# Chunked grouped state-space mixer with convolution, gating and group normalisation

A Trainium2 kernel in raw Bass, and a series of changes to it. Each change is traced through the code, then its result is given.

After a prologue, `mixer` runs eight groups of eight head pairs on five engine queues; group 0 is emitted once, and `Fori(1, G)` repeats the body for the others. The tensor engine projects weight tiles into banks 0 and 1 as split products, then forms scores, transposes, chunk states and outputs in the other banks. The scalar engine evacuates taps and evaluates tanh, exponentials and squares; the vector engine convolves, gates, carries the state and combines; the pool engine forms low weight parts, decayed inputs, gated products and sums of squares. The last half pair, the normalisation and the output projection of a group run inside the next group, or after the loop for the last. Each `did` raises a named semaphore, and each `need` waits for group times per-group count plus an index, so these counts, with the order of each queue, protect the shared buffers.

## The inputs

The reference program's inputs, by name, type and shape:

~~~text
L0_attn_input_states: float32 [1, 1024, 512]
L0_attn_in_proj_w: float32 [18560, 512]
L0_attn_conv_w: float32 [10240, 1, 4]
L0_attn_conv_b: float32 [10240]
L0_attn_dt_bias: float32 [128]
L0_attn_A_log: float32 [128]
L0_attn_D: float32 [128]
L0_attn_norm_w: float32 [8192]
L0_attn_out_w: float32 [512, 8192]
L0_ffn_W_base: float32 [512, 512]
L0_ffn_b_base: float32 [512]
L0_ffn_W_router: float32 [8, 512]
L0_ffn_A: float32 [8, 16, 512]
L0_ffn_B: float32 [8, 512, 16]
~~~

## The kernel

This version passes the check below. Parts that the changes do not touch are left out, as marked.

~~~python
from contextlib import ExitStack
import concourse.bass as bass
from concourse import mybir
ALU = mybir.AluOpType
ACT = mybir.ActivationFunctionType
F32 = mybir.dt.float32
F32R = mybir.dt.float32r
U32 = mybir.dt.uint32
AX = mybir.AxisListType
P = 128
L = 1024
HID = 512
KT = HID // P
H, HP, N, G, K = 128, 64, 128, 8, 4
INTER = H * HP
CS = 128
NC = L // CS
HALF = L // 2
CH = HALF // CS
GH = H // G
NP = INTER // G // P
NT = 2 + 2 * NP
AHEAD = 3
EPS = 1e-5
E_, R_ = 8, 16
LORA_SCALE = 2.0
def split_terms(hi, lo, xhi, xlo):
    return ((hi, xhi), (hi, xlo), (lo, xhi))
def prologue(nc, d, xnh, xnl):
    with ExitStack() as ctx:
        def sb(name, shape, dt=F32):
            return ctx.enter_context(nc.sbuf_tensor(name, shape, dt))
        def sem(name):
            return ctx.enter_context(nc.semaphore(name))
        ps = ctx.enter_context(nc.psum_tensor("pro_ps", [P, 8, 512], F32))
# ... lines 36 to 43 left out
        RA = E_ * R_ + E_
# ... lines 45 to 80 left out
        FX, FD, FR, FT, FH, FF = 0, 8, 10, 18, 24, 26
        def bank(f):
            return ps[:, f % 8, :]
        def lo_part(dve, m):
            dve.wait_ge(s_xh, m + 1)
            dve.tensor_tensor(xnl[:, :, m * P:(m + 1) * P], bank(FX + m).rearrange("p (k t) -> p k t", k=KT),
                              xnh[:, :, m * P:(m + 1) * P], ALU.subtract).then_inc(s_xl, 1)
        @block.sync
        def _(sp):
# ... lines 90 to 96 left out
            sp.dma_start(bt[:, :], d["bt"]).then_inc(s_bt, 16)
            sp.dma_start(bb[:, :], d["bb"].broadcast_to([P, HID])).then_inc(s_bt, 16)
            sp.wait_ge(s_da, 4)
            sp.dma_start(d["hl"][0], chi[:, :].bitcast(F32)).then_inc(s_st, 16)
# ... lines 101 to 105 left out
            sp.dma_start(d["sT"].rearrange("g p a -> p g a"),
                         sT[:, :, :, :, :].rearrange("p g a c h -> p g (a c h)")).then_inc(s_st, 16)
            for m in range(NC):
                sp.wait_ge(s_f2, m + 1)
# ... lines 110 to 190 left out
            def hi(n, dst, src, loaded):
                act.wait_ge(loaded, 16)
                act.copy(dst[:, :], src[:, :]).then_inc(s_hi, 1)
# ... lines 194 to 228 left out
        def _(dve):
            chain = [0]
            def link(ins):
                chain[0] += 1
                ins.then_inc(s_dv, 1)
                dve.wait_ge(s_dv, chain[0])
# ... lines 235 to 239 left out
            dve.wait_ge(s_stat, 2 * NC)
            dve.tensor_scalar(ve[:, :], mv[:, :, 1], EPS, None, ALU.add).then_inc(s_ve, 1)
            dve.wait_ge(s_rstd, 1)
            for m in range(NC):
                dve.tensor_scalar(xin[:, m, :], xin[:, m, :], mv[:, m, 0:1], rstd[:, m:m + 1],
                                  ALU.subtract, ALU.mult).then_inc(s_xn, 1)
                if m:
                    lo_part(dve, m - 1)
# ... lines 248 to 269 left out
            def route(ins):
                nr[0] += 1
                ins.then_inc(s_rt, 1)
                dve.wait_ge(s_rt, nr[0])
            def per_token(x):
                return x.broadcast_to([P, NC, E_])
# ... lines 276 to 296 left out
            link(dve.reciprocal(rr[:, :], d1[:, :]))
            dve.tensor_tensor(lnw[:, :], lnw[:, :], u[:, :], ALU.mult).then_inc(s_stat, 1)
            dve.wait_ge(s_stat, 2 * NC + 1)
            dve.tensor_tensor(rr[:, :], rr[:, :], lnw[:, :], ALU.mult).then_inc(s_stat, 1)
            dve.wait_ge(s_stat, 2 * NC + 2)
            dve.scalar_tensor_tensor(dt[:, :], v[:, :], 0.0, rr[:, :], ALU.max, ALU.add).then_inc(s_stat, 1)
# ... lines 303 to 321 left out
            for m in range(NC):
# ... lines 323 to 327 left out
                dve.scalar_tensor_tensor(ff[:, m % 2, :], th[:, m % 2, :], 1.0, ff[:, m % 2, :],
                                         ALU.add, ALU.mult).then_inc(s_f2, 1)
def mixer(nc, d, xnh, xnl):
    with ExitStack() as ctx:
        def sb(name, shape, dt=F32):
            return ctx.enter_context(nc.sbuf_tensor(name, shape, dt))
        per = {}
        def sem(name, per_group=0):
            s = ctx.enter_context(nc.semaphore(name))
            per[name] = per_group
            return s, name
        ps = ctx.enter_context(nc.psum_tensor("ps", [P, 8, 512], F32))
# ... lines 340 to 398 left out
        def need(eng, event, g, k, back=0):
            s, name = event
            n = per[name]
            k -= back * n
            if isinstance(g, int):
                if g * n + k > 0:
                    eng.wait_ge(s, g * n + k)
            elif n + k > 0:
                eng.wait_ge(s, g * n + k)
        def did(ins, event):
            ins.then_inc(event[0], 1)
        def sl(h):
            return slice(h * HALF, (h + 1) * HALF)
        def bank(b):
            return ps[:, b, :]
        def chunk(c):
            return slice(c * CS, (c + 1) * CS)
        SPREAD = {(0, 0): 0, (0, 1): 1, (0, "E"): 2, (1, 0): 3, (1, 1): 4, (1, "E"): 5}
        OUT_BANKS = (2, 3, 6, 7)
        def spread_bank(p, h, a):
            return 4 + (6 * p + SPREAD[h, a]) % 2
        block = ctx.enter_context(nc.Block())
        @block.sync
        def _(sp):
            def load_w(g, n):
                need(sp, w_lo, g, n - 1)
                sp.dma_start(wraw[:, n % 2, :], d["wt"][g * NT + n]).then_inc(wraw_in[n % 2][0], 16)
            def group(g):
                need(sp, conv, g, 0)
                sp.dma_start(cpar[:, :, :], d["cpar"][g]).then_inc(cpar_in[0], 16)
                load_w(g, 3)
                load_w(g, 4)
                need(sp, y_done, g, 0)
                sp.dma_start(sT[:, :, :, :], d["sT"][g].rearrange("p (a c h) -> p a c h", a=3, c=NC))\
                    .then_inc(sc_in[0], 16)
                sp.dma_start(cdec[:, :, :], d["cdec"][:, bass.ds(g * GH, GH)].unsqueeze(0)
                             .broadcast_to([P, NC, GH])).then_inc(sc_in[0], 16)
                for s in range(2):
                    sp.dma_start(cg[s * GH:(s + 1) * GH, :].bitcast(F32), d["hl"][s, bass.ds(g * GH, GH), :])\
                        .then_inc(sc_in[0], 16)
                sp.dma_start(dn[:, :, :], d["dn"][g]).then_inc(dn_in[0], 16)
                load_w(g, 5)
                need(sp, out_made, g, 0)
                sp.dma_start(ow[:, :, :], d["owt"][g]).then_inc(ow_in[0], 16)
                for n in range(6, NT + AHEAD):
                    load_w(g, n)
# ... lines 445 to 449 left out
            for m in range(NC):
# ... lines 451 to 453 left out
                if m >= 2:
                    sp.wait_ge(fin_add[0], m - 1)
                sp.dma_start(xc[:, 0, sl(m % 2)], d["g2"][m]).then_inc(fin_in[m % 2][0], 16)
                sp.dma_start(xc[:, 1, sl(m % 2)], d["x"][m]).then_inc(fin_in[m % 2][0], 16)
                if m >= 1:
                    sp.wait_ge(fin_add[0], m)
# ... lines 460 to 465 left out
        def _(pool):
            pool.memset(ident[:, :], 0.0).then_inc(const[0], 1)
            pool.memset(tri[:, :], 1.0).then_inc(const[0], 1)
            pool.memset(ones[:, :], 1.0).then_inc(const[0], 1)
            pool.memset(mhalf[:, :], -0.5).then_inc(const[0], 1)
            pool.memset(raw[:, 0:K - 1], 0.0).then_inc(const[0], 1)
            pool.memset(prev[:, 0, :], 0.0).then_inc(const[0], 1)
            pool.memset(oacc[:, :, :], 0.0).then_inc(const[0], 1)
            pool.wait_ge(const[0], 7)
            pool.affine_select(out=ident[:, :], in_=ident[:, :], compare_op=ALU.not_equal, fill=1.0, base=0,
                               pattern=[[-1, P]], channel_multiplier=1).then_inc(const[0], 1)
            pool.affine_select(out=tri[:, :], in_=tri[:, :], compare_op=ALU.is_ge, fill=0.0, base=0,
                               pattern=[[1, P]], channel_multiplier=-1).then_inc(const[0], 1)
            pool.wait_ge(const[0], 9)
            pick = xdl[:, 0:GH]
            pool.tensor_tensor(pick, ident[:, 0:GH], ident[:, GH:2 * GH], ALU.add).then_inc(const[0], 1)
            pool.memset(cg[:, :].bitcast(F32), 0.0).then_inc(const[0], 1)
            pool.wait_ge(const[0], 11)
            pool.tensor_copy(one_head[:, :], pick).then_inc(const[0], 1)
            pool.tensor_copy(two_heads[:, :, :].rearrange("p n (a q) -> p (n a) q", a=2),
                             pick.unsqueeze(2).broadcast_to([P, GH, HP])).then_inc(const[0], 1)
            def low(g, n):
                need(pool, w_hi, g, n + 1)
                did(pool.tensor_tensor(wl[:, n % 3, :], wraw[:, n % 2, :], wh[:, n % 3, :], ALU.subtract), w_lo)
            def xdl_(g, p, h):
                need(pool, xdt_done, g, 2 * p + h + 1)
                need(pool, chunk_states, g, 2 * p + h - 1)
                did(pool.tensor_tensor(xdl[:, sl(h)].rearrange("p (c a q) -> p c a q", c=CH, a=2),
                                       xdt[:, sl(h)].rearrange("p (c a q) -> p c a q", c=CH, a=2),
                                       sT[:, 2, h * CH:(h + 1) * CH, 2 * p:2 * p + 2].unsqueeze(3)
                                       .broadcast_to([P, CH, 2, HP]), ALU.mult), xdl_done)
            def gate(g, p, h, back=0):
                need(pool, y_done, g, 2 * p + h + 1, back)
                need(pool, z_done, g, 2 * p + h + 1, back)
                if p == 0 and h == 0:
                    need(pool, out_made, g, 0)
                did(pool.tensor_tensor(gT[:, p, sl(h)], y[:, h, :], zb[:, p % 2, sl(h)], ALU.mult), gated)
            def add_sq(g, p, h, back=0):
                need(pool, squared, g, 2 * p + h + 1, back)
                if p == 0:
                    need(pool, var_made, g, 0)
                    i = pool.tensor_tensor(sqa[:, sl(h)], sqb[:, h, :], ones[:, :].broadcast_to([P, HALF]), ALU.mult)
                else:
                    need(pool, sq_added, g, 2 * p + h - 1, back)
                    i = pool.tensor_tensor(sqa[:, sl(h)], sqa[:, sl(h)], sqb[:, h, :], ALU.add)
                did(i, sq_added)
            def norm(g, back):
                need(pool, var_out, g, 1, back)
                need(pool, out_added, g, 0, back)
                did(pool.tensor_tensor(rs[:, :], varS[:, :], mhalf[:, :], ALU.pow), rs_made)
            def group(g, first):
                if first:
                    for n in range(AHEAD):
                        low(g, n)
                else:
                    gate(g, NP - 1, 1, 1)
                if not first:
                    add_sq(g, NP - 1, 0, 1)
                    add_sq(g, NP - 1, 1, 1)
                low(g, 3)
                low(g, 4)
                if not first:
                    norm(g, 1)
                low(g, 5)
                need(pool, sc_in, g, 64)
                for p in range(NP):
                    xdl_(g, p, 0)
                    if p:
                        gate(g, p - 1, 1)
                    if 6 + 2 * p < NT + AHEAD:
                        low(g, 6 + 2 * p)
                    xdl_(g, p, 1)
                    if p:
                        add_sq(g, p - 1, 0)
                        add_sq(g, p - 1, 1)
                    if 7 + 2 * p < NT + AHEAD:
                        low(g, 7 + 2 * p)
                    gate(g, p, 0)
            group(0, True)
            with pool.Fori(1, G) as g:
                group(g, False)
            gate(G, NP - 1, 1, 1)
            add_sq(G, NP - 1, 0, 1)
            add_sq(G, NP - 1, 1, 1)
            norm(G, 1)
            for m in range(NC):
                pool.wait_ge(fin_mul[0], m + 1)
                if m >= 2:
                    pool.wait_ge(fin_st[m % 2][0], 16 * (m // 2))
                pool.tensor_tensor(lm[:, m % 2, :], lm[:, 2 + m % 2, :], xc[:, 1, sl(m % 2)], ALU.add)\
                    .then_inc(fin_add[0], 1)
        @block.tensor
        def _(pe):
            def project(g, n, h):
                need(pe, w_hi, g, n + 1)
                need(pe, w_lo, g, n + 1)
                if n == 0 or (n >= 4 and n % 2 == 0):
                    need(pe, z_done, g, n - 4 + h + 1 if n else h - 1)
                else:
                    t = {1: 0, 2: 1}.get(n, 2 + (n - 3) // 2)
                    need(pe, tap_out, g, 2 * t + h + 1)
                i = 0
                for k in range(KT):
                    for wt, xt in split_terms(wh, wl, xnh, xnl):
                        mm = pe.matmul(bank(h), wt[:, n % 3, k * P:(k + 1) * P], xt[:, k, sl(h)],
                                       start=i == 0, stop=i == 3 * KT - 1)
                        i += 1
                did(mm, projected)
            def variance(g, back):
                need(pe, sq_added, g, 2 * NP, back)
                need(pe, lag, g, 4 * NP, back)
                for m in range(NC):
                    mm = pe.matmul(bank(4)[:, m:m + 1], sqa[:, chunk(m)], ones[:, :], start=True, stop=True)
                did(mm, var_made)
            def output(g, m, back):
                if m == 0:
                    need(pe, gated, g, 2 * NP, back)
                    need(pe, ow_scaled, g, NP, back)
                if m < 4:
                    event, k = ((xdt_done, 2 * NP), (state_step, 13 * NP), (y_sum, 2 * NP), (inter_scaled, 2 * NP))[m]
                    need(pe, event, g, k, back)
                else:
                    need(pe, out_added, g, m - 3, back)
                for p in range(NP):
                    mm = pe.matmul(bank(OUT_BANKS[m % 4]), gT[:, p, chunk(m)], ow[:, p, :],
                                   start=p == 0, stop=p == NP - 1)
                did(mm, out_made)
            def score(g, h):
                if h == 0:
                    need(pe, x_done, g, 2)
                need(pe, out_added, g, -NC + 5 + h)
                for c in range(CH):
                    cc = chunk(h * CH + c)
                    mm = pe.matmul(bank(2 + h)[:, chunk(c)], xdt[:, cc], ct[:, cc], start=True, stop=True)
                did(mm, scores)
            def turn_b(g, h):
                need(pe, out_added, g, -NC + 7 + h)
                for c in range(CH):
                    mm = pe.transpose(bank(6 + h)[:, chunk(c)], xdt[:, chunk(h * CH + c)], ident[:, :])
                did(mm, b_turned)
            def turn_x(g, p, h):
                need(pe, x_done, g, 3 + p)
                if (p, h) == (0, 0):
                    need(pe, s_out, g, 1)
                else:
                    need(pe, xdt_done, g, 2 * p + h)
                for c in range(CH):
                    mm = pe.transpose(bank(2)[:, chunk(c)], xc[:, p % 2, chunk(h * CH + c)], ident[:, :])
                did(mm, x_turned)
            def spread_(g, p, h, a):
                k = SPREAD[h, a]
                event, n = ((lag, 4 * p), (e_done, 2 * p), (lag, 4 * p + 1), (lag, 4 * p + 2),
                            (e_done, 2 * p + 1), (lag, 4 * p + 3))[k]
                need(pe, event, g, n)
                if p == 0 and k == 0:
                    need(pe, var_out, g, 0)
                    need(pe, sc_in, g, 64)
                sel = two_heads[:, p, :] if a == "E" else \
                    one_head[:, 2 * p + a:2 * p + a + 1].broadcast_to([P, P])
                out = bank(spread_bank(p, h, a))
                did(pe.matmul(out, sel, cg[:, sl(h)], start=True, stop=True), spread)
            def states(g, p, h):
                need(pe, xdl_done, g, 2 * p + h + 1)
                if (p, h) == (0, 0):
                    need(pe, s_out, g, 2)
                    need(pe, b_out, g, 2)
                else:
                    need(pe, state_step, g, 13 * p + 7 * h)
                for c in range(CH - h):
                    cc = chunk(h * CH + c)
                    mm = pe.matmul(bank(3)[:, chunk(c)], btok[:, cc], xdl[:, cc], start=True, stop=True)
                did(mm, chunk_states)
            def intra(g, p, h, back=0):
                need(pe, m_done, g, 4 * p + 2 * h + 2, back)
                if (p, h) == (0, 0):
                    need(pe, b_out, g, 2)
                else:
                    need(pe, y_sum, g, 2 * p + h, back)
                for c in range(CH):
                    for a in range(2):
                        mm = pe.matmul(bank(6)[a * HP:(a + 1) * HP, chunk(c)],
                                       xdt[:, (h * CH + c) * CS + a * HP:(h * CH + c) * CS + (a + 1) * HP],
                                       lm[:, 2 * h + a, chunk(c)], start=True, stop=True)
                did(mm, y_intra)
            def inter(g, p, h, back=0):
                need(pe, state_step, g, 13 * p + (13 if h else 5), back)
                if (p, h) != (0, 0):
                    need(pe, inter_scaled, g, 2 * p + h, back)
                for c in range(CH):
                    cc = h * CH + c
                    mm = pe.matmul(bank(7)[:, chunk(c)], prev[:, cc, :], ct[:, chunk(cc)], start=True, stop=True)
                did(mm, y_inter)
            def group(g, first):
                project(g, 0, 0)
                project(g, 0, 1)
                if not first:
                    intra(g, NP - 1, 1, 1)
                    inter(g, NP - 1, 1, 1)
                project(g, 1, 0)
                project(g, 1, 1)
                if not first:
                    variance(g, 1)
                    for m in range(4):
                        output(g, m, 1)
                project(g, 2, 0)
                project(g, 2, 1)
                if not first:
                    for m in range(4, NC):
                        output(g, m, 1)
                project(g, 3, 0)
                project(g, 3, 1)
                score(g, 0)
                score(g, 1)
                turn_b(g, 0)
                turn_b(g, 1)
                for p in range(NP):
                    more = p + 1 < NP
                    turn_x(g, p, 0)
                    spread_(g, p, 0, 0)
                    spread_(g, p, 0, 1)
                    if p:
                        intra(g, p - 1, 1)
                        inter(g, p - 1, 1)
                    if more:
                        project(g, 4 + 2 * p, 0)
                    turn_x(g, p, 1)
                    states(g, p, 0)
                    if more:
                        project(g, 4 + 2 * p, 1)
                    states(g, p, 1)
                    spread_(g, p, 0, "E")
                    spread_(g, p, 1, 0)
                    intra(g, p, 0)
                    if more:
                        project(g, 5 + 2 * p, 0)
                    inter(g, p, 0)
                    spread_(g, p, 1, 1)
                    if more:
                        project(g, 5 + 2 * p, 1)
                    spread_(g, p, 1, "E")
            pe.wait_ge(const[0], 13)
            group(0, True)
            with pe.Fori(1, G) as g:
                group(g, False)
            intra(G, NP - 1, 1, 1)
            inter(G, NP - 1, 1, 1)
            variance(G, 1)
            for m in range(NC):
                output(G, m, 1)
        @block.scalar
        def _(act):
            def high(g, n):
                need(act, wraw_in[n % 2], g, 16 * (n // 2 + 1))
                need(act, projected, g, 2 * n - 4)
                did(act.copy(wh[:, n % 3, :], wraw[:, n % 2, :]), w_hi)
            def take(g, t, n, h):
                need(act, projected, g, 2 * n + h + 1)
                need(act, conv, g, 3 * t)
                need(act, x_done, g, t)
                did(act.copy(raw[:, K - 1 + h * HALF:K - 1 + (h + 1) * HALF], bank(h)), raw_out)
                did(act.activation(acc[:, sl(h)], bank(h), ACT.Identity, bias=cpar[:, t, K:K + 1],
                                   scale=cpar[:, t, K - 1:K]), tap_out)
            def tanh(g, t):
                need(act, conv, g, 3 * t + 3)
                did(act.activation(th[:, :], acc[:, :], ACT.Tanh), tanh_x)
            def tanh_gate(g, p, h):
                need(act, projected, g, 2 * (3 + 2 * p) + h + 1)
                need(act, gated, g, 2 * p + h - 3)
                did(act.activation(zb[:, p % 2, sl(h)], bank(h), ACT.Tanh, scale=0.5), tanh_z)
            def decays(g, p, h, a):
                need(act, spread, g, 6 * p + SPREAD[h, a] + 1)
                need(act, y_intra, g, 2 * p + h - 1)
                for c in range(CH):
                    i = act.activation(lm[:, 2 * h + a, chunk(c)], bank(spread_bank(p, h, a))[:, chunk(c)], ACT.Relu,
                                       bias=sT[:, 0, h * CH + c, 2 * p + a:2 * p + a + 1], scale=-1.0)
                did(i, lag)
                need(act, lag, g, 4 * p + 2 * h + a + 1)
                did(act.activation(lm[:, 2 * h + a, :], lm[:, 2 * h + a, :], ACT.Exp, scale=-1.0), decay)
            def decay_rows(g, p, h):
                need(act, spread, g, 6 * p + SPREAD[h, "E"] + 1)
                need(act, inter_scaled, g, 2 * p + h - 1)
                did(act.activation(e2[:, h, :], bank(spread_bank(p, h, "E")), ACT.Exp), e_done)
            def square(g, p, h, back=0):
                need(act, gated, g, 2 * p + h + 1, back)
                need(act, sq_added, g, 2 * p + h - 1, back)
                did(act.activation(sqb[:, h, :], gT[:, p, sl(h)], ACT.Square), squared)
            def b_by_token(g, h):
                need(act, b_turned, g, h + 1)
                need(act, chunk_states, g, 0)
                did(act.copy(btok[:, sl(h)], bank(6 + h)), b_out)
            def scale_out(g, p):
                if p == 0:
                    need(act, ow_in, g, 16)
                    need(act, dn_in, g, 16)
                did(act.activation(ow[:, p, :], ow[:, p, :], ACT.Copy, scale=dn[:, 1, p:p + 1]), ow_scaled)
            def group(g, first):
                if first:
                    for n in range(AHEAD):
                        high(g, n)
                need(act, cpar_in, g, 16)
                did(act.mul(cpar[:, :, :], cpar[:, :, :], 0.5), cpar_half)
                need(act, cpar_half, g, 1)
                for t in range(3):
                    take(g, t, t, 0)
                    take(g, t, t, 1)
                    high(g, 3 + t)
                    if t == 0 and not first:
                        square(g, NP - 1, 0, 1)
                        square(g, NP - 1, 1, 1)
                    tanh(g, t)
                tanh_gate(g, 0, 0)
                tanh_gate(g, 0, 1)
                b_by_token(g, 0)
                b_by_token(g, 1)
                need(act, sc_in, g, 64)
                for p in range(NP):
                    more = p + 1 < NP
                    if 6 + 2 * p < NT + AHEAD:
                        high(g, 6 + 2 * p)
                    decays(g, p, 0, 0)
                    decays(g, p, 0, 1)
                    if p:
                        square(g, p - 1, 0)
                        square(g, p - 1, 1)
                    if more:
                        take(g, 3 + p, 4 + 2 * p, 0)
                        take(g, 3 + p, 4 + 2 * p, 1)
                    if 7 + 2 * p < NT + AHEAD:
                        high(g, 7 + 2 * p)
                    decay_rows(g, p, 0)
                    decays(g, p, 1, 0)
                    scale_out(g, p)
                    if more:
                        tanh(g, 3 + p)
                        tanh_gate(g, p + 1, 0)
                    decays(g, p, 1, 1)
                    if more:
                        tanh_gate(g, p + 1, 1)
                    decay_rows(g, p, 1)
            group(0, True)
            with act.Fori(1, G) as g:
                group(g, False)
            square(G, NP - 1, 0, 1)
            square(G, NP - 1, 1, 1)
        @block.vector
        def _(dve):
            def convolve(g, t):
                need(dve, raw_out, g, 2 * t + 2)
                need(dve, tap_out, g, 2 * t + 2)
                for k in range(1, K):
                    if k > 1:
                        need(dve, conv, g, 3 * t + k - 1)
                    did(dve.scalar_tensor_tensor(acc[:, :], raw[:, K - 1 - k:K - 1 - k + L],
                                                 cpar[:, t, K - 1 - k:K - k], acc[:, :], ALU.mult, ALU.add), conv)
            def silu(g, t):
                need(dve, tanh_x, g, t + 1)
                if t == 0:
                    dst = xdt[:, :]
                    need(dve, y_intra, g, 0)
                    need(dve, xdl_done, g, 0)
                elif t == 1:
                    dst = ct[:, :]
                    need(dve, y_inter, g, 0)
                else:
                    p = t - 2
                    dst = xc[:, p % 2, :]
                    need(dve, x_turned, g, 2 * p - 2)
                    need(dve, y_done, g, 2 * p - 2)
                did(dve.scalar_tensor_tensor(dst, th[:, :], 1.0, acc[:, :], ALU.add, ALU.mult), x_done)
            def silu_gate(g, p, h):
                need(dve, tanh_z, g, 2 * p + h + 1)
                did(dve.scalar_tensor_tensor(zb[:, p % 2, sl(h)], zb[:, p % 2, sl(h)], 1.0, bank(h),
                                             ALU.add, ALU.mult), z_done)
            def take_scores(g, h):
                need(dve, scores, g, h + 1)
                did(dve.tensor_tensor(sc[:, sl(h)].rearrange("p (c i) -> p c i", c=CH),
                                      bank(2 + h).rearrange("p (c i) -> p c i", c=CH),
                                      tri[:, :].unsqueeze(1).broadcast_to([P, CH, CS]), ALU.mult), s_out)
            def xdt_(g, p, h):
                need(dve, x_turned, g, 2 * p + h + 1)
                need(dve, y_intra, g, 2 * p + h - 1)
                need(dve, xdl_done, g, 2 * p + h - 1)
                if p == 0:
                    need(dve, scores, g, 2)
                    need(dve, b_turned, g, 2)
                did(dve.tensor_tensor(xdt[:, sl(h)].rearrange("p (c a q) -> p c a q", c=CH, a=2),
                                      bank(2).rearrange("p (c a q) -> p c a q", c=CH, a=2),
                                      sT[:, 1, h * CH:(h + 1) * CH, 2 * p:2 * p + 2].unsqueeze(3)
                                      .broadcast_to([P, CH, 2, HP]), ALU.mult), xdt_done)
            def carry(g, p, h):
                need(dve, chunk_states, g, 2 * p + h + 1)
                need(dve, y_inter, g, 2 * p)
                n = 13 * p + 7 * h
                for c in range(CH - h):
                    cc = h * CH + c
                    if cc == 0:
                        did(dve.tensor_copy(prev[:, 1, :], bank(3)[:, chunk(0)]), state_step)
                        n += 1
                        continue
                    need(dve, state_step, g, n)
                    for a in range(2):
                        w = slice(a * HP, (a + 1) * HP)
                        did(dve.scalar_tensor_tensor(prev[:, cc + 1, w], prev[:, cc, w],
                                                     cdec[:, cc, 2 * p + a:2 * p + a + 1],
                                                     bank(3)[:, c * CS + a * HP:c * CS + (a + 1) * HP],
                                                     ALU.mult, ALU.add), state_step)
                        n += 1
            def decayed_scores(g, p, h, a):
                need(dve, decay, g, 4 * p + 2 * h + a + 1)
                did(dve.tensor_tensor(lm[:, 2 * h + a, :], lm[:, 2 * h + a, :], sc[:, sl(h)], ALU.mult), m_done)
            def combine(g, p, h, back=0):
                need(dve, y_inter, g, 2 * p + h + 1, back)
                need(dve, e_done, g, 2 * p + h + 1, back)
                need(dve, gated, g, 2 * p + h - 1, back)
                did(dve.tensor_tensor(y[:, h, :], bank(7), e2[:, h, :], ALU.mult), inter_scaled)
                need(dve, inter_scaled, g, 2 * p + h + 1, back)
                need(dve, y_intra, g, 2 * p + h + 1, back)
                did(dve.tensor_tensor(y[:, h, :], bank(6), y[:, h, :], ALU.add), y_sum)
                need(dve, y_sum, g, 2 * p + h + 1, back)
                did(dve.scalar_tensor_tensor(y[:, h, :], xc[:, p % 2, sl(h)], dn[:, 0, p:p + 1], y[:, h, :],
                                             ALU.mult, ALU.add), y_done)
            def add_out(g, m, back):
                need(dve, out_made, g, m + 1, back)
                if m == 0:
                    need(dve, rs_made, g, 1, back)
                need(dve, out_added, g, m + 1 - NC, back)
                did(dve.scalar_tensor_tensor(oacc[:, m, :], bank(OUT_BANKS[m % 4]), rs[:, m:m + 1], oacc[:, m, :],
                                             ALU.mult, ALU.add), out_added)
            def take_var(g, back):
                need(dve, var_made, g, 1, back)
                need(dve, rs_made, g, 0, back)
                did(dve.tensor_scalar(varS[:, :], bank(4)[:, 0:NC], 1.0 / (NP * P), 4 * EPS, ALU.mult, ALU.add),
                    var_out)
            def group(g, first):
                if not first:
                    combine(g, NP - 1, 1, 1)
                need(dve, cpar_half, g, 1)
                convolve(g, 0)
                silu(g, 0)
                if not first:
                    take_var(g, 1)
                convolve(g, 1)
                silu(g, 1)
                if not first:
                    for m in range(4):
                        add_out(g, m, 1)
                convolve(g, 2)
                silu(g, 2)
                if not first:
                    for m in range(4, NC):
                        add_out(g, m, 1)
                silu_gate(g, 0, 0)
                silu_gate(g, 0, 1)
                take_scores(g, 0)
                take_scores(g, 1)
                need(dve, sc_in, g, 64)
                need(dve, dn_in, g, 16)
                for p in range(NP):
                    more = p + 1 < NP
                    xdt_(g, p, 0)
                    if p:
                        combine(g, p - 1, 1)
                    decayed_scores(g, p, 0, 0)
                    decayed_scores(g, p, 0, 1)
                    xdt_(g, p, 1)
                    carry(g, p, 0)
                    carry(g, p, 1)
                    if more:
                        convolve(g, 3 + p)
                    decayed_scores(g, p, 1, 0)
                    combine(g, p, 0)
                    if more:
                        silu(g, 3 + p)
                        silu_gate(g, p + 1, 0)
                    decayed_scores(g, p, 1, 1)
                    if more:
                        silu_gate(g, p + 1, 1)
            dve.wait_ge(const[0], 13)
            group(0, True)
            with dve.Fori(1, G) as g:
                group(g, False)
            combine(G, NP - 1, 1, 1)
            take_var(G, 1)
            for m in range(NC):
                add_out(G, m, 1)
                need(dve, out_added, G - 1, m + 1)
                dve.wait_ge(fin_in[m % 2][0], 32 * (m // 2 + 1))
                if m >= 2:
                    dve.wait_ge(fin_add[0], m - 1)
                dve.scalar_tensor_tensor(lm[:, 2 + m % 2, :], oacc[:, m, :], 0.5, xc[:, 0, sl(m % 2)],
                                         ALU.mult, ALU.mult).then_inc(fin_mul[0], 1)
def build(nc, d):
    d["hl"] = nc.dram_tensor("cum_parts", (2, H, L), F32).ap()
    d["sT"] = nc.dram_tensor("token_scalars", (G, P, 3 * NC * GH), F32).ap()
    d["cdec"] = nc.dram_tensor("chunk_decays", (NC, H), F32).ap()
    d["g2"] = nc.dram_tensor("ffn_factor", (NC, P, HID), F32).ap()
    with ExitStack() as ctx:
        xnh = ctx.enter_context(nc.sbuf_tensor("xnT_hi", [P, KT, L], F32R))
        xnl = ctx.enter_context(nc.sbuf_tensor("xnT_lo", [P, KT, L], F32R))
        prologue(nc, d, xnh, xnl)
        mixer(nc, d, xnh, xnl)
def lay_out(a):
    import numpy as np
    def tiles(w):
        return w.reshape(-1, P, KT, P).transpose(0, 3, 2, 1)
    def arr(x):
        return np.ascontiguousarray(x)
    x = a["L0_attn_input_states"].reshape(NC, P, HID)
    w = a["L0_attn_in_proj_w"]
    gate, xs, b, c, dt = (w[i:j] for i, j in ((0, INTER), (INTER, 2 * INTER), (2 * INTER, 2 * INTER + G * N),
                                               (2 * INTER + G * N, 2 * INTER + 2 * G * N),
                                               (2 * INTER + 2 * G * N, 2 * INTER + 2 * G * N + H)))
    gt, xt, bt, ct = (tiles(t) for t in (gate, xs, b, c))
    pairs = np.stack([xt.reshape(G, NP, P, KT, P), gt.reshape(G, NP, P, KT, P)], 2).reshape(G, 2 * NP, P, KT, P)
    wt = np.concatenate([bt[:, None], ct[:, None], pairs], 1).reshape(G * NT, P, KT * P)
# ... lines 981 to 990 left out
    def moving(w):
        return w.reshape(-1, KT, P).transpose(2, 1, 0).reshape(P, -1)
# ... lines 993 to 999 left out
def kernel(**inputs):
    import numpy as np
    import concourse.bacc as bacc
    from concourse.bass_utils import run_bass_kernel_spmd
    arrays = lay_out({k: np.asarray(v) for k, v in inputs.items()})
    nc = bacc.Bacc("TRN2", target_bir_lowering=False, num_devices=1)
    d = {k: nc.dram_tensor(k + "_in", v.shape, F32, kind="ExternalInput").ap() for k, v in arrays.items()}
    d["out"] = nc.dram_tensor("out", (NC, P, HID), F32, kind="ExternalOutput").ap()
    build(nc, d)
    r = run_bass_kernel_spmd(nc, [{k + "_in": v for k, v in arrays.items()}], core_ids=[0])
    return r.results[0]["out"].reshape(1, L, HID)
~~~

## The check

Each version is built for the chip and then run in the instruction-level simulator with its race detector on. The run must end, and the outputs must be finite and agree with the reference within bounds. A version can fail by a data race (a PSUM bank conflict among them), a semaphore race, a deadlock, NaN or inf, wrong values, a read of memory that it has not written, or a refusal by the build. The simulator fills memory that was never written with NaN and refuses most reads of bytes that still belong to an earlier tile.

## Change 1, to the kernel above

~~~diff
--- before.py
+++ after.py
@@ -796,10 +796,10 @@
                     decays(g, p, 1, 0)
                     scale_out(g, p)
                     if more:
-                        tanh(g, 3 + p)
                         tanh_gate(g, p + 1, 0)
                     decays(g, p, 1, 1)
                     if more:
+                        tanh(g, 3 + p)
                         tanh_gate(g, p + 1, 1)
                     decay_rows(g, p, 1)
             group(0, True)
@@ -930,15 +930,14 @@
                     xdt_(g, p, 1)
                     carry(g, p, 0)
                     carry(g, p, 1)
-                    if more:
-                        convolve(g, 3 + p)
                     decayed_scores(g, p, 1, 0)
                     combine(g, p, 0)
                     if more:
-                        silu(g, 3 + p)
+                        convolve(g, 3 + p)
                         silu_gate(g, p + 1, 0)
                     decayed_scores(g, p, 1, 1)
                     if more:
+                        silu(g, 3 + p)
                         silu_gate(g, p + 1, 1)
             dve.wait_ge(const[0], 13)
             group(0, True)
~~~

The change moves tanh(g, 3 + p) after decays(g, p, 1, 1) on the scalar engine and, on the vector engine, convolve(g, 3 + p) after combine(g, p, 0) and silu(g, 3 + p) after decayed_scores(g, p, 1, 1). Two things are to be checked: whether the waits of silu_gate(g, p + 1, 0) and tanh(g, 3 + p) can all be met in the new queue orders, and whether acc and th are each rewritten only after their last reader.

`silu_gate(g, p + 1, 0)` waits for `tanh_z` 2p+3 from `tanh_gate(g, p + 1, 0)`. That call needs `gated` 2p-1, given by `gate(g, p - 1, 0)`, and `project(g, 5 + 2 * p, 0)`, whose `tap_out` 2(3+p)+1 comes from a `take` earlier on the scalar queue. None of these needs `convolve(g, 3 + p)` or `tanh(g, 3 + p)`.

`tanh(g, 3 + p)` needs `conv` 3(3+p)+3. `convolve` needs both takes and stands behind `combine(g, p, 0)`, which is fed by `inter(g, p, 0)` and `decay_rows(g, p, 0)`. `decayed_scores(g, p, 1, 1)` needs `decays(g, p, 1, 1)`, now ahead of `tanh` on the scalar queue. Every supplier precedes its waiter, so the waits can all be met.

`silu(g, 3 + p)` is the last reader of `acc` and `th`, and it raises `x_done` to 4+p. The next writer of `acc` is `take(g, 4 + p, ...)`, which waits for exactly `x_done` 4+p. The next `tanh` follows that take on the strictly ordered scalar queue, so `th` is protected by the same wait. In the last pair no conv tile remains, and the next group's first `take` waits for all ten `x_done`.

Verdict: it passes the check.

Result: the version passed the check.

## Change 2, on top of change 1

~~~diff
--- before.py
+++ after.py
@@ -762,6 +762,9 @@
                 if first:
                     for n in range(AHEAD):
                         high(g, n)
+                else:
+                    square(g, NP - 1, 0, 1)
+                    square(g, NP - 1, 1, 1)
                 need(act, cpar_in, g, 16)
                 did(act.mul(cpar[:, :, :], cpar[:, :, :], 0.5), cpar_half)
                 need(act, cpar_half, g, 1)
@@ -897,9 +900,9 @@
                 did(dve.tensor_scalar(varS[:, :], bank(4)[:, 0:NC], 1.0 / (NP * P), 4 * EPS, ALU.mult, ALU.add),
                     var_out)
             def group(g, first):
+                need(dve, cpar_half, g, 1)
                 if not first:
                     combine(g, NP - 1, 1, 1)
-                need(dve, cpar_half, g, 1)
                 convolve(g, 0)
                 silu(g, 0)
                 if not first:
~~~

The change adds two square calls for the previous group before the cpar_in wait and moves the vector engine's cpar_half wait ahead of combine(g, NP - 1, 1, 1). Two things are to be checked: whether cpar_half can be incremented without the gated count that depends on that combine, and whether squared rises per group by the count that need assumes.

Group 0's pool loop issues `gate(g, p, 0)` eight times and `gate(g, p - 1, 1)` seven times, so `gated` ends at 15. The vector loop likewise leaves `y_done` at 15. In group 1, `square(g, NP - 1, 0, 1)` needs `gated` 15 and proceeds, but `square(g, NP - 1, 1, 1)` needs 16.

The sixteenth gate is the pool's first call of group 1 and needs `y_done` 16. Only `combine(g, NP - 1, 1, 1)` gives that, and it now stands behind `need(dve, cpar_half, g, 1)`, which asks for 2. Group 0 gave 1; the second comes from `act.mul`, queued behind the two squares. Scalar waits for pool, pool for vector, vector for scalar, so the kernel deadlocks.

`squared` is a second fault. The squares under `t == 0` remain, so a later group makes 14 + 2 + 2 = 18 calls where `need` assumes 16. `add_sq(g, 0, 0)` of group 1 would find its 17 reached before its own square ran. That lies behind `act.mul`, so the circle is met first.

Verdict: it deadlocks.

Result: the version deadlocked.

~~~text
DeadlockException: Deadlock detected!
simulate(): machine quiescent with 29 timeline(s) still parked — deadlock:
  core 0 I-1292: parked on SemWait { wait: SyncWait { sync_type: semaphore, id: 172, ant_name: Some("y_done"), wait_mode: sem_ge_reg, wait_value: None, wait_reg: Some("Pool_tmp_1289") }, receive_overhead_ns: 8 }
  core 0 I-2742: parked on DeviceAcquire { device: Engine { engine: PE, component: WAIT_STAGE }, role: OTHER, parts: DeviceParts { mask: 65535, mode: 0 } }
  core 0 I-2742: parked on SemWait { wait: SyncWait { sync_type: semaphore, id: 148, ant_name: Some("tap_out"), wait_mode: sem_ge_reg, wait_value: None, wait_reg: Some("PE_tmp_2739") }, receive_overhead_ns: 29 }
  core 0 I-2743: parked on DeviceAcquire { device: Engine { engine: PE, component: WAIT_STAGE }, role: OTHER, parts: DeviceParts { mask: 65535, mode: 0 } }
[cut]
~~~

## Change 3, on top of change 1

~~~diff
--- before.py
+++ after.py
@@ -762,6 +762,9 @@
                 if first:
                     for n in range(AHEAD):
                         high(g, n)
+                else:
+                    square(g, NP - 1, 0, 1)
+                    square(g, NP - 1, 1, 1)
                 need(act, cpar_in, g, 16)
                 did(act.mul(cpar[:, :, :], cpar[:, :, :], 0.5), cpar_half)
                 need(act, cpar_half, g, 1)
@@ -769,9 +772,6 @@
                     take(g, t, t, 0)
                     take(g, t, t, 1)
                     high(g, 3 + t)
-                    if t == 0 and not first:
-                        square(g, NP - 1, 0, 1)
-                        square(g, NP - 1, 1, 1)
                     tanh(g, t)
                 tanh_gate(g, 0, 0)
                 tanh_gate(g, 0, 1)
~~~

The change moves the scalar engine's two square calls for the previous group's last pair from after high(g, 3) to before the cpar_in wait. Two things are to be checked: whether the gated counts that square awaits can be reached without any later scalar instruction of this group, and whether each half of sqb is rewritten only after add_sq has read its earlier contents.

`square(g, NP - 1, 0, 1)` needs the previous group's 15th `gated`, the last pool call of that group. `square(g, NP - 1, 1, 1)` needs the 16th, from `gate(g, NP - 1, 1, 1)`, the pool's first call here. It waits for `combine(g, NP - 1, 1, 1)`, which the vector queue holds ahead of its `cpar_half` wait.

That combine needs the 16th `e_done`, the previous group's last scalar call, and `intra` and `inter` on the tensor queue. Ahead of those in this group stand only `project(g, 0, 0)` and `project(g, 0, 1)`. Their tile is number 18 of the previous group, already passed through `high` and `low` because `NT + AHEAD` is 21, and `z_done` is complete from that group too. No later scalar instruction of this group is needed.

The earlier contents of `sqb` came from pair 6. The squares wait for `sq_added` 13 and 14, which are `add_sq(g, 6, 0)` and `add_sq(g, 6, 1)`, both in the previous group's pool loop. Each half is therefore read before it is rewritten. `squared` still rises 14 + 2 = 16 per group.

Verdict: it passes the check.

Result: the version passed the check.
